# A change to a kernel

A Trainium2 kernel in raw Bass. Each change is traced through the code before it is run; then its result is given, and at the end why.

## The inputs

From the reference program:

~~~python
kernel_name = 'mk_gnn_resnorm_d1_gnn_r8_41c574'
_drawn_inputs = setup_inputs
def setup_inputs(seed: int=0):
    np.random.seed(seed)
    _w = jnp.asarray
    def _rec_inputs():
        import jax
        import jax.numpy as jnp
        _gk = jax.random.key(seed)
        x = -0.0003713 + 1 * jax.random.normal(jax.random.fold_in(_gk, 1), (6250, 128), jnp.float32)
        _s = jax.random.randint(jax.random.fold_in(_gk, 2), (50000,), 0, 6250, jnp.int32)
        _d = jax.random.randint(jax.random.fold_in(_gk, 3), (50000,), 0, 6250, jnp.int32)
        _loop = jnp.arange(6250, dtype=jnp.int32)
        src = jnp.concatenate([_s, _d, _loop])
        dst = jnp.concatenate([_d, _s, _loop])
        _o = jnp.argsort(dst, stable=True)
        src = src[_o]
        dst = dst[_o]
        edge_attr_128 = 9.41057e-06 + 1 * jax.random.normal(jax.random.fold_in(_gk, 12), (106250, 128), jnp.float32)
        return (x, src, dst, edge_attr_128)
    x, src, dst, edge_attr_128 = _rec_inputs()
    def _L0_gnn_setup():
        import jax, jax.numpy as jnp
        import numpy as np
        N_NODES = 12500
        N_EDGES = 200000
        D_NODE = 128
        D_EDGE = 128
        D_GLOB = 16
        D_HID = 256
        N_GRAPHS = 64
        key = jax.random.key(seed)
        ks = jax.random.split(key, 8)
        x = jax.random.normal(ks[0], (N_NODES, D_NODE), dtype=jnp.float32)
        edge_index = jax.random.randint(ks[1], (2, N_EDGES), 0, N_NODES, dtype=jnp.int64)
        edge_attr = jax.random.normal(ks[2], (N_EDGES, D_EDGE), dtype=jnp.float32)
        u = jax.random.normal(ks[3], (N_GRAPHS, D_GLOB), dtype=jnp.float32)
        batch = jnp.sort(jax.random.randint(ks[4], (N_NODES,), 0, N_GRAPHS, dtype=jnp.int64))
        d_in = D_NODE + D_EDGE + D_GLOB
        W1 = jax.random.normal(ks[5], (d_in, D_HID), dtype=jnp.float32) / np.sqrt(d_in)
        b1 = jnp.zeros((D_HID,), dtype=jnp.float32)
        W2 = jax.random.normal(ks[6], (D_HID, D_NODE), dtype=jnp.float32) / np.sqrt(D_HID)
        b2 = jnp.zeros((D_NODE,), dtype=jnp.float32)
        return {'x': x, 'edge_index': edge_index, 'edge_attr': edge_attr, 'u': u, 'batch': batch, 'W1': W1, 'b1': b1, 'W2': W2, 'b2': b2}
    _L0_gnn_all = _L0_gnn_setup()
    _L0_gnn_in = {k: v for k, v in _L0_gnn_all.items() if k in ('u', 'W1', 'b1', 'W2', 'b2')}
    del _L0_gnn_all
    return {'x': x, 'src': src, 'dst': dst, 'edge_attr_128': edge_attr_128, 'L0_gnn_u': _L0_gnn_in['u'], 'L0_gnn_W1': _L0_gnn_in['W1'], 'L0_gnn_b1': _L0_gnn_in['b1'], 'L0_gnn_W2': _L0_gnn_in['W2'], 'L0_gnn_b2': _L0_gnn_in['b2']}
def setup_inputs(seed=0):
    import zlib
    import numpy as np
    out = dict(_drawn_inputs(seed))
    spreads = {'L0_gnn_b1': (0.0, 0.31), 'L0_gnn_b2': (0.0, 0.1)}
    factors = {}
    for name, (base, spread) in spreads.items():
        noise = np.random.default_rng([zlib.crc32(name.encode()), seed]).standard_normal(out[name].shape)
        drawn = base * np.exp(spread * noise) if base else spread * noise
        out[name] = jnp.asarray(drawn.astype(out[name].dtype))
    for name, factor in factors.items():
        out[name] = (out[name] * factor).astype(out[name].dtype)
    return out
~~~

## The kernel

This version passes the check below. Parts that the changes do not touch are left out, as marked.

~~~python
from contextlib import ExitStack
import concourse.bass as bass
from concourse import mybir
ALU = mybir.AluOpType
ACT = mybir.ActivationFunctionType
AX_X = mybir.AxisListType.X
F32 = mybir.dt.float32
I32 = mybir.dt.int32
P = 128
WIN = 32
R = 3
C = 4
ROWS = 128
TILES = C * R
SPAN = 112
EDGES_WIN = R * ROWS
EDGES_GRP = C * EDGES_WIN
SLOTS = 12
PAIR = 2
BUFFERS = 5
AHEAD = 5
IT = 6
BASE_PITCH = 8
BLOCK = 512
J = BLOCK // P
EPS = 1e-5
GEN_TILES = 10
COMPLETE_AT = [6, 12, 18, 24, 30, 36, 40, 46, 52, 58, 60, 64, 66, 67, 68]
SINGLE0 = 66
LATE_LOAD_AT = [2, 3, 4, 5, 7, 8]
LATE_TURN_STEP = [3, 5, 6]
LATE_SUM_STEP = [5, 6, 7]
def gnn_resnorm_kernel(nc: bass.Bass, x: bass.AP, dst: bass.AP, edges: bass.AP, u: bass.AP,
                       w1: bass.AP, b1: bass.AP, w2: bass.AP, b2: bass.AP, out: bass.AP):
    n_nodes, d = x.shape
    n_edges = edges.shape[0]
    d_glob = u.shape[1]
    hid = w1.shape[1]
    m_chunks = hid // P
    assert d == P and hid % P == 0 and w1.shape[0] == 2 * d + d_glob
    full_grp = n_edges // EDGES_GRP
    rest_edges = n_edges - full_grp * EDGES_GRP
    n_grp = full_grp + 1
    rest_wins, part_edges = divmod(rest_edges, EDGES_WIN)
    rest_rows, rest_tiles = divmod(part_edges, R)
    last_wins = rest_wins + 1
    agg_cols = (n_nodes // BLOCK + 1) * BLOCK
    assert rest_wins < C and 0 < rest_tiles and 0 < rest_rows < ROWS
    pad0 = (n_grp - 1) // WIN * WIN
    assert n_grp <= P and agg_cols >= n_nodes - 1 + SPAN
    n_big = 10
    late0 = n_big * BLOCK
    half = BLOCK // 2
    odd0 = late0 + 3 * half
    odd_nodes = n_nodes - odd0 - 2 * P
    odd_cut = odd_nodes // 16 * 16
    assert 0 < odd_nodes < P
    pieces = [(b * BLOCK, P, J) for b in range(n_big)]
    pieces += [(late0 + h * half, P, J // 2) for h in range(3)]
    pieces += [(odd0, odd_nodes, 1), (n_nodes - 2 * P, P, 1), (n_nodes - P, P, 1)]
    n_pieces = len(pieces)
    A, B, C_, ODD, E, END = range(n_big, n_pieces)
    LAST = n_big - 1
    x_slot = [sum(p[2] for p in pieces[:n]) for n in range(n_pieces)]
    x_slots = sum(p[2] for p in pieces)
    complete_at = COMPLETE_AT + [n_grp]
    assert len(complete_at) == n_pieces
    least_at = [(complete_at[n], pieces[n + 1][0]) for n in range(n_pieces - 1)]
    batch_first = list(range(0, SINGLE0, PAIR)) + list(range(SINGLE0, n_grp)) + [n_grp]
    n_batch = len(batch_first) - 1
    def groups(b):
        return range(batch_first[b], batch_first[b + 1])
    hidden_step = [batch_first.index(c) for c in complete_at]
    out_step = [min(h + 1, n_batch) for h in hidden_step]
    y_step = out_step
    moments_step = [o + (n < LAST) for n, o in enumerate(out_step)]
    root_step = [m + 1 for m in moments_step]
    scale_step = root_step
    pool_scaled = range(LAST, E)
    assert all(a < b for a, b in zip(hidden_step, hidden_step[1:])) and hidden_step[END] == n_batch
    made_by = [min(b + 3 + sum(hidden_step[n] <= b for n in range(AHEAD - 2)), n_batch) for b in range(n_batch)]
    late_parts = [(A, B), (C_, ODD), (E, END)]
    turns = sorted([(1 if n == 0 else out_step[n - 1], (n,)) for n in range(n_big)]
                   + list(zip(LATE_TURN_STEP, late_parts)))
    x_order = [n for _, part in turns for n in part]
    turned_at = {part[0]: k for k, (_, part) in enumerate(turns)}
    x_load_at = {1: 0} | {complete_at[n - 1]: n for n in range(1, n_big)}
    hidden_x_step = [max(h - 1, turns[turned_at[n]][0] + 1) for n, h in enumerate(hidden_step[:n_big])]
    last_x_step = hidden_x_step[LAST]
    gen_steps = n_edges // (GEN_TILES * P)
    gen_rest = n_edges - gen_steps * GEN_TILES * P
    assert 0 < gen_rest <= P and GEN_TILES < 2 * TILES
    gen_blocks = agg_cols // BLOCK
    gen_x = n_nodes // P
    gen_odd = n_nodes - gen_x * P
    gen_cut = gen_odd // 16 * 16
    with ExitStack() as ctx:
        def sb(name, shape, dt=F32):
            return ctx.enter_context(nc.sbuf_tensor(name, shape, dt))
        def psum(name, shape):
            return ctx.enter_context(nc.psum_tensor(name, shape, F32))
        def sem(name):
            return ctx.enter_context(nc.semaphore(name))
        edge_ring = sb("edge_ring", [P, SLOTS, TILES, d])
        onehot = sb("onehot", [P, BUFFERS, PAIR * TILES, WIN])
        sums = sb("sums", [P, 2, PAIR, d])
        agg_t = sb("agg_t", [P, agg_cols])
        dst_rows = sb("dst_rows", [P, C, EDGES_WIN], I32)
        local_rows = sb("local_rows", [P, C, EDGES_WIN])
        local_t = sb("local_t", [P, n_grp * TILES])
        base_rows = -(-n_grp // IT)
        base_row = sb("base_row", [1, base_rows * IT], I32)
        bases = sb("bases", [1, base_rows * BASE_PITCH], I32)
        rel = sb("rel", [P, C])
        rel_t = sb("rel_t", [C, P])
        win_row = sb("win_row", [C, 1])
        rel_cols = sb("rel_cols", [P, n_grp])
        to_window = sb("to_window", [C, P])
        place = sb("place", [P, BUFFERS, PAIR, SPAN])
        base_f = sb("base_f", [P, C])
        least_base = sb("least_base", [P, 1])
        late_base = sb("late_base", [P, len(least_at)])
        row_no = sb("row_no", [P, 1])
        viol = sb("viol", [P, 6, C])
        extreme = sb("extreme", [P, 2, C])
        worst = sb("worst", [P, 1])
        worst_row = sb("worst_row", [1, 1])
        flag = sb("flag", [1, 1], I32)
        iota = sb("iota", [P, BLOCK])
        ident = sb("ident", [P, P])
        w1_x = sb("w1_x", [P, hid])
        w1_a = sb("w1_a", [P, hid])
        w1_u = sb("w1_u", [d_glob, hid])
        u_col = sb("u_col", [d_glob, 1])
        b1_col = sb("b1_col", [P, m_chunks])
        bias = sb("bias", [P, m_chunks])
        w2_sb = sb("w2_sb", [P, m_chunks, d])
        b2_rows = sb("b2_rows", [P, d])
        half_b2 = sb("half_b2", [P, d])
        x_all = sb("x_all", [P, x_slots, d])
        x_t = sb("x_t", [P, 2, BLOCK])
        x_t_late = sb("x_t_late", [P, n_nodes - late0])
        x_hid_late = sb("x_hid_late", [P, m_chunks, 2 * half])
# ... lines 144 to 160 left out
        def rows(n, buffer):
            _, p, j = pieces[n]
            return buffer[0:p, x_slot[n]:x_slot[n] + j]
        def hidden_bank(n, m):
            _, p, j = pieces[n]
            if n < n_big:
                return hid_ps[m][:]
            bank, at = {A: (hid_ps[0], 0), B: (hid_ps[1], 0), C_: (keep_ps[0], 0), ODD: (xt_ps, 0),
                        E: (keep_ps[1], 0), END: ((xt_ps, 2 * P), (keep_ps[1], P))[m]}[n]
            return bank[:, at + m * p * j:at + (m + 1) * p * j]
        def late_cols(n):
            node0, p, j = pieces[n]
            return slice(node0 - late0, node0 - late0 + p * j)
        def part_cols(k):
            return slice(late_cols(late_parts[k][0]).start, late_cols(late_parts[k][-1]).stop)
        def hidden_out(n, m):
            _, p, j = pieces[n]
            to = hid_t[:, n % 2, m] if n < n_big else hid_t_late[:, (n - n_big) % 3, m, 0:p * j]
            return to
        def out_bank(n):
            return {B: hid_ps[0], ODD: hid_ps[0], E: hid_ps[1]}.get(n, out_ps)
# ... lines 182 to 249 left out
        PREP_BASE_F, PREP_EXTREME, PREP_VIOL, PREP_WORST_ROW = 2, 3, 4, 5
        rel_at, spread_at, worst_at = (slice(n * P, n * P + n_grp) for n in range(3))
        n_weights = 7
        turned_to = [xt_ps, hid_ps[0], hid_ps[1], keep_ps[0]]
        assert R * n_grp <= BLOCK and len(turned_to) == C
        WORST_STEP = out_step[1] - 2
        CHECK0 = WORST_STEP - 4
        assert out_step[0] < WORST_STEP and CHECK0 >= 0
        n_stores = 2 + (n_pieces - n_big) + 1
        block = ctx.enter_context(nc.Block())
        @block.sync
        def _(sp):
# ... lines 262 to 287 left out
            def load_x(n):
                node0, p, j = pieces[n]
                sp.dma_start(rows(n, x_all).rearrange("p j f -> p (j f)"),
                             x[node0:node0 + p * j, :].rearrange("(p j) f -> p (j f)", j=j)
                             ).then_inc(x_landed[n], 16)
            def load_x_late(k):
                n = A + k
                landed = x_landed[n_big + min(k // 2, 2)]
                if n == ODD:
                    for r0, r1 in ((0, odd_cut), (odd_cut, odd_nodes)):
                        sp.dma_start(x_all[r0:r1, x_slot[n]], x[odd0 + r0:odd0 + r1, :]).then_inc(landed, 16)
                    return
                node0, p, j = pieces[n]
                sp.dma_start(rows(n, x_all).rearrange("p j f -> p (j f)"),
                             x[node0:node0 + p * j, :].rearrange("(p j) f -> p (j f)", j=j)).then_inc(landed, 16)
# ... lines 303 to 313 left out
            def store(n0, n1):
                node0, p, j = pieces[n0]
                nodes = sum(pieces[n][1] * pieces[n][2] for n in range(n0, n1))
                src = x_all[0:p, x_slot[n0]:x_slot[n0] + (n1 - n0) * j].rearrange("p (n j) f -> p n (j f)", j=j)
                to = out[node0:node0 + nodes, :].rearrange("(n p j) f -> p n (j f)", p=p, j=j)
                cut = p if p == P else odd_cut
                sp.dma_start(to[0:cut], src[0:cut]).then_inc(stored, 16)
                if cut < p:
                    sp.dma_start(to[cut:p], src[cut:p]).then_inc(stored, 16)
            def wait_scaled(n):
                if n in pool_scaled:
                    sp.wait_ge(late_normalized, n - pool_scaled.start + 1)
                else:
                    sp.wait_ge(normalized, sum(m not in pool_scaled for m in range(n + 1)))
            wait_scaled(LAST - 1)
            store(0, LAST)
            for n in range(LAST, n_pieces):
                wait_scaled(n)
                store(n, n + 1)
# ... lines 333 to 367 left out
        def _(pool):
# ... lines 369 to 387 left out
            def add_half_b2(k):
                pool.wait_ge(x_turned, k + 1)
                for n in turns[k][1]:
                    _, p, j = pieces[n]
                    xn = rows(n, x_all)
                    nc.gpsimd.tensor_tensor(xn, xn, half_b2[0:p].unsqueeze(1).broadcast_to([p, j, d]),
                                            ALU.add).then_inc(xb_ready, 1)
            def scale_rows(n):
                _, p, j = pieces[n]
                pool.wait_ge(rstd_ready, n + 1)
                for slot in range(x_slot[n], x_slot[n] + j):
                    last = nc.gpsimd.tensor_scalar(x_all[0:p, slot], x_all[0:p, slot], mean_var[0:p, slot, 0:1],
                                                   rstd[0:p, slot:slot + 1], ALU.subtract, ALU.mult)
                last.then_inc(late_normalized, 1)
            for b in range(scale_step[END] + 1):
                for k, (turn_step, _) in enumerate(turns):
                    if turn_step == b:
                        add_half_b2(k)
                for n in pool_scaled:
                    if scale_step[n] == b:
                        scale_rows(n)
        @block.scalar
        def _(act):
# ... lines 411 to 419 left out
            ]
            assert len(loads) == n_weights
            act.dma_start(base_row[0:1, 0:n_grp],
                          dst.rearrange("(o e) -> o e", o=1)[:, 0:n_edges:EDGES_GRP],
# ... lines 424 to 430 left out
                               ps[0:ROWS, 0:R * n_grp].rearrange("p (r g) -> p r g", g=n_grp)).then_inc(local_t_ready, 1)
            def copy_batch(b):
                k = len(groups(b))
                act.wait_ge(group_summed, batch_first[b + 1])
                if b >= 2:
                    act.wait_ge(batch_turned, b - 1)
                w = C * WIN if b < n_batch - 1 else last_wins * WIN
                nc.scalar.copy(sums[0:w, b % 2, 0:k], sum_ps[0:w, 0:k * d].rearrange("s (k f) -> s k f", k=k)
                               ).then_inc(batch_copied, 1)
            def copy_x_t(k):
                part = turns[k][1]
                act.wait_ge(x_turned, k + 1)
                if 2 <= part[0] < n_big:
                    act.wait_ge(hidden_summed, m_chunks * (part[0] - 1))
                at = 0
                for n in part:
                    _, p, j = pieces[n]
                    to = x_t[:, n % 2] if n < n_big else x_t_late[:, late_cols(n)]
                    last = nc.scalar.copy(to.rearrange("f (p j) -> f j p", j=j),
                                          xt_ps[:, at:at + p * j].rearrange("f (j p) -> f j p", j=j))
                    at += p * j
                last.then_inc(x_t_ready, 1)
            def keep_chunk(m):
                act.wait_ge(late_x_summed, m + 1)
                nc.scalar.copy(x_hid_late[:, m], keep_ps[m][:, 0:2 * half]).then_inc(late_x_kept, 1)
            def relu(n):
                _, p, j = pieces[n]
                for m in range(m_chunks):
                    if n < n_big or n == END:
                        act.wait_ge(hidden_summed, m_chunks * n + m + 1)
                    elif n <= B:
                        act.wait_ge(late_added, m_chunks * (n - A) + m + 1)
                    else:
                        act.wait_ge(hidden_summed, m_chunks * (n + 1))
                    if m == 0 and (2 <= n < n_big or n >= n_big + 3):
                        act.wait_ge(out_summed, n - 1 if n < n_big else n - 2)
                    src = x_hid_late[:, m, late_cols(n)] if A <= n <= B else hidden_bank(n, m)
                    nc.scalar.activation(hidden_out(n, m).rearrange("h (j p) -> h j p", j=j),
                                         src.rearrange("h (p j) -> h j p", j=j), ACT.Relu,
                                         bias=bias[:, m:m + 1]).then_inc(hidden_ready, 1)
            def root(n):
                _, p, _ = pieces[n]
                act.wait_ge(moments_ready, n + 1)
                nc.scalar.activation(rows(n, std), rows(n, mean_var)[:, :, 1], ACT.Sqrt,
                                     bias=eps_col[0:p]).then_inc(std_ready, 1)
            for b in range(n_batch):
                copy_batch(b)
                if b == 0:
                    act.wait_ge(weights_landed, 16 * n_weights)
                    nc.scalar.mul(half_b2[:], b2_rows[:], 0.5).then_inc(half_b2_ready, 1)
                if b == 1:
                    act.wait_ge(bias_summed, 1)
                    for m in range(m_chunks):
                        last = nc.scalar.activation(bias[:, m:m + 1], out_ps[:, m:m + 1], ACT.Identity,
                                                    bias=b1_col[:, m:m + 1])
                    last.then_inc(bias_ready, 1)
                    act.wait_ge(bias_ready, 1)
                for n in range(LAST):
                    if root_step[n] == b:
                        root(n)
                for n in range(n_pieces):
                    if hidden_step[n] == b:
                        relu(n)
                for n in range(LAST, E):
                    if root_step[n] == b:
                        root(n)
                if LATE_SUM_STEP[0] == b:
                    for m in range(m_chunks):
                        keep_chunk(m)
                for k, (turn_step, _) in enumerate(turns):
                    if turn_step == b:
                        copy_x_t(k)
            relu(END)
            root(E)
            root(END)
            act.wait_ge(flag_ready, 1)
            general = act.value_load(flag[0:1, 0:1], min_val=0, max_val=1)
            with act.If(general > 0):
                act.wait_ge(gen_start, 1)
                def gen_piece(n, p):
                    act.wait_ge(gen_x_turned, n + 1)
                    nc.scalar.copy(x_t[:, 0, 0:p], xt_ps[:, 0:p]).then_inc(gen_x_t_ready, 1)
                    for m in range(m_chunks):
                        act.wait_ge(gen_hidden_summed, m_chunks * n + m + 1)
                        nc.scalar.activation(hid_t[:, 0, m, 0:p], hid_ps[m][:, 0:p], ACT.Relu,
                                             bias=bias[:, m:m + 1]).then_inc(gen_hidden_ready, 1)
                    act.wait_ge(gen_moments_ready, n + 1)
                    nc.scalar.activation(std[0:p, 0:1], mean_var[0:p, 0, 1:2], ACT.Sqrt,
                                         bias=eps_col[0:p]).then_inc(gen_std_ready, 1)
                with act.Fori(0, gen_x) as n:
                    gen_piece(n, P)
                gen_piece(gen_x, gen_odd)
        @block.vector
        def _(dve):
            nc.vector.memset(dst_rows[pad0:pad0 + WIN].rearrange("g c e -> g (c e)")[:, rest_edges:],
                             n_nodes - 1).then_inc(pad_set, 1)
            if n_grp % IT:
                nc.vector.memset(base_row[0:1, n_grp:], 0)
            nc.vector.memset(eps_col[:], EPS).then_inc(pad_set, 1)
            dve.wait_ge(consts_ready, 1)
            for n, (g, least) in enumerate(least_at):
                last = nc.vector.tensor_scalar(late_base[:, n:n + 1], row_no[:], g - 0.5, float(least),
                                               ALU.is_gt, ALU.mult)
            last.then_inc(pad_set, 1)
            dve.wait_ge(pad_set, 3)
            nc.vector.tensor_reduce(least_base[:], late_base[:], AX_X, ALU.max).then_inc(pad_set, 1)
            dve.wait_ge(bases_landed, 16)
            nc.vector.tensor_scalar(bases[0:1, :].rearrange("o (k i) -> o k i", i=BASE_PITCH)[:, :, 0:IT],
                                    base_row[0:1, :].rearrange("o (k i) -> o k i", i=IT),
                                    float(n_nodes - 1), 0.0, ALU.min, ALU.max).then_inc(prep, 1)
            dve.wait_ge(dst_landed, 48)
            nc.vector.tensor_copy(base_f[0:n_grp], dst_rows[0:n_grp, :, 0]).then_inc(prep, 1)
            dve.wait_ge(prep, PREP_BASE_F)
            nc.vector.tensor_scalar(rel[0:n_grp], base_f[0:n_grp], base_f[0:n_grp, 0:1], None,
                                    ALU.subtract).then_inc(rel_ready, 1)
            for c in range(C):
                nc.vector.tensor_tensor(local_rows[0:n_grp, c], dst_rows[0:n_grp, c],
                                        base_f[0:n_grp, c:c + 1].broadcast_to([n_grp, EDGES_WIN]),
                                        ALU.subtract).then_inc(local_made, 1)
            dve.wait_ge(rel_turned, 1)
            nc.vector.tensor_scalar(rel_t[:, 0:n_grp], out_ps[0:C, rel_at], win_row[:], None,
                                    ALU.subtract).then_inc(rel_t_ready, 1)
            dve.wait_ge(rel_spread, 1)
            nc.vector.tensor_scalar(rel_cols[:], out_ps[:, spread_at], row_no[:], None,
                                    ALU.add).then_inc(rel_cols_ready, 1)
            dve.wait_ge(local_made, C)
            def make_onehot(b):
                g, k = batch_first[b], len(groups(b))
                if b >= BUFFERS:
                    dve.wait_ge(group_summed, batch_first[b - BUFFERS + 1])
                loc = local_t[0:ROWS, g * TILES:(g + k) * TILES].unsqueeze(2).broadcast_to([ROWS, k * TILES, WIN])
                cols = iota[0:ROWS, 0:WIN].unsqueeze(1).broadcast_to([ROWS, k * TILES, WIN])
                nc.vector.tensor_tensor(onehot[0:ROWS, b % BUFFERS, 0:k * TILES], cols, loc,
                                        ALU.is_equal).then_inc(onehot_ready, 1)
            def make_place(b):
                g, k = batch_first[b], len(groups(b))
                if b >= BUFFERS:
                    dve.wait_ge(batch_turned, b - BUFFERS + 1)
                if k == 1:
                    nc.vector.tensor_scalar(place[:, b % BUFFERS, 0], iota[:, 0:SPAN], rel_cols[:, g:g + 1], None,
                                            ALU.is_equal).then_inc(place_ready, 1)
                else:
                    cols = iota[:, 0:SPAN].unsqueeze(1).broadcast_to([P, k, SPAN])
                    at = rel_cols[:, g:g + k].unsqueeze(2).broadcast_to([P, k, SPAN])
                    nc.vector.tensor_tensor(place[:, b % BUFFERS, 0:k], cols, at, ALU.is_equal).then_inc(place_ready, 1)
            loaded = {}
            def load_bases(k):
                n = min(IT, n_grp - k * IT)
                _, vals = nc.values_load_multi_w_load_instructions(
                    bases[0:1, k * BASE_PITCH:k * BASE_PITCH + n], engines=[mybir.EngineType.DVE],
                    min_val=0, max_val=n_nodes - 1,
                    skip_runtime_bounds_check_because="bases were clamped to the nodes on the chip")
                return vals
            def add_batch(b):
                for i, g in enumerate(groups(b)):
                    if g % IT == 0:
                        loaded["bases"] = load_bases(g // IT)
                    if i == 0:
                        dve.wait_ge(batch_turned, b + 1)
                    if g > 0:
                        dve.wait_ge(group_added, g)
                    to = agg_t[:, bass.ds(loaded["bases"][g % IT], SPAN)]
                    nc.vector.tensor_tensor(to, to, turn_ps[:, i * SPAN:(i + 1) * SPAN],
                                            ALU.add).then_inc(group_added, 1)
            def norm_step(n, step):
                _, p, j = pieces[n]
                y_n, stats_n, moments_n = rows(n, x_all), rows(n, stats), rows(n, mean_var)
                std_n, rstd_n = rows(n, std), rows(n, rstd)
                if step == 0:
                    dve.wait_ge(out_summed, n + 1)
                    dve.wait_ge(xb_ready, x_order.index(n) + 1)
                    y_flat = y_n.rearrange("p j f -> p (j f)")
                    nc.vector.scalar_tensor_tensor(
                        out=y_flat, in0=y_flat, scalar=2.0, in1=out_bank(n)[0:p, 0:j * d],
                        op0=ALU.mult, op1=ALU.add).then_inc(y_ready, 1)
                elif step == 1:
                    dve.wait_ge(y_ready, n + 1)
                    for jj in range(j):
                        last = nc.vector.bn_stats(stats_n[:, jj], y_n[:, jj])
                    last.then_inc(stats_ready, 1)
                elif step == 2:
                    dve.wait_ge(stats_ready, n + 1)
                    for jj in range(j):
                        last = nc.vector.bn_aggr(moments_n[:, jj], stats_n[:, jj])
                    last.then_inc(moments_ready, 1)
                elif step == 3:
                    dve.wait_ge(std_ready, n + 1)
                    nc.vector.reciprocal(rstd_n, std_n).then_inc(rstd_ready, 1)
                elif step == 4:
                    dve.wait_ge(rstd_ready, n + 1)
                    for jj in range(j):
                        last = nc.vector.tensor_scalar(y_n[:, jj], y_n[:, jj], moments_n[:, jj, 0:1],
                                                       rstd_n[:, jj:jj + 1], ALU.subtract, ALU.mult)
                    last.then_inc(normalized, 1)
            def add_x_hidden(n):
                dve.wait_ge(hidden_summed, m_chunks * (n + 1))
                if n == A:
                    dve.wait_ge(late_x_kept, m_chunks)
                for m in range(m_chunks):
                    xh = x_hid_late[:, m, late_cols(n)]
                    nc.vector.tensor_tensor(xh, hidden_bank(n, m), xh, ALU.add).then_inc(late_added, 1)
            def check(step):
                if step == 0:
                    nc.vector.tensor_reduce(extreme[0:n_grp, 0], local_rows[0:n_grp], AX_X, ALU.max)
                elif step == 1:
                    nc.vector.tensor_reduce(extreme[0:n_grp, 1], local_rows[0:n_grp], AX_X, ALU.min).then_inc(prep, 1)
                elif step == 2:
                    dve.wait_ge(prep, PREP_EXTREME)
                    dve.wait_ge(pad_set, 4)
                    nc.vector.tensor_scalar(viol[0:n_grp, 0], extreme[0:n_grp, 0], float(WIN - 1), None, ALU.subtract)
                    nc.vector.tensor_scalar(viol[0:n_grp, 1], extreme[0:n_grp, 1], -1.0, None, ALU.mult)
                    nc.vector.tensor_scalar(viol[0:n_grp, 2], base_f[0:n_grp], -1.0, least_base[0:n_grp],
                                            ALU.mult, ALU.add)
                    nc.vector.tensor_scalar(viol[0:n_grp, 3], base_f[0:n_grp], float(n_nodes - 1), None,
                                            ALU.subtract)
                    nc.vector.tensor_scalar(viol[0:n_grp, 4], rel[0:n_grp], float(SPAN - WIN), None, ALU.subtract)
                    nc.vector.tensor_scalar(viol[0:n_grp, 5], rel[0:n_grp], -1.0, None, ALU.mult).then_inc(prep, 1)
                    dve.wait_ge(prep, PREP_VIOL)
                    nc.vector.tensor_reduce(worst[0:n_grp], viol[0:n_grp].rearrange("g v c -> g (v c)"), AX_X,
                                            ALU.max).then_inc(worst_ready, 1)
                elif step == 3:
                    dve.wait_ge(worst_turned, 1)
                    nc.vector.tensor_reduce(worst_row[0:1], out_ps[0:1, worst_at], AX_X,
                                            ALU.max).then_inc(prep, 1)
                    dve.wait_ge(prep, PREP_WORST_ROW)
                    nc.vector.tensor_scalar(flag[0:1], worst_row[0:1], 0.0, None, ALU.is_gt).then_inc(flag_ready, 1)
            dve.wait_ge(local_t_ready, C)
            make_onehot(0)
            dve.wait_ge(rel_cols_ready, 1)
            make_place(0)
            make_onehot(1)
            dve.wait_ge(agg_zeroed, 1)
            for b in range(n_batch):
                if b == WORST_STEP + 1:
                    check(3)
                for n in (A, B):
                    if hidden_step[n] == b:
                        add_x_hidden(n)
                add_batch(b)
                for m in range(made_by[b - 1] if b > 0 else 2, made_by[b]):
                    make_onehot(m)
                    make_place(m - 1)
                if b == n_batch - AHEAD - 1:
                    make_place(n_batch - 1)
                if CHECK0 <= b < CHECK0 + 3:
                    check(b - CHECK0)
                for n in range(END):
                    if y_step[n] == b:
                        norm_step(n, 0)
                    if moments_step[n] == b:
                        norm_step(n, 1)
                        norm_step(n, 2)
                    if scale_step[n] == b:
                        norm_step(n, 3)
                        if n not in pool_scaled:
                            norm_step(n, 4)
            norm_step(E, 3)
            norm_step(E, 4)
            for step in range(5):
                norm_step(END, step)
            general = dve.value_load(flag[0:1, 0:1], min_val=0, max_val=1)
            with dve.If(general > 0):
                dve.wait_ge(gen_start, 1)
                nc.vector.memset(agg_t[:], 0.0).then_inc(gen_zeroed, 1)
                dve.wait_ge(gen_zeroed, 1)
                def gen_match(tiles, tile_rows, t0, rel_count, tiles_before, adds_before):
                    for t in range(tiles):
                        dve.wait_ge(gen_tile_used, tiles_before + t - 1)
                        nc.vector.tensor_scalar(gen_onehot[0:tile_rows, t % 2], iota[0:tile_rows],
                                                gen_rel[0:tile_rows, t0 + t:t0 + t + 1], None,
                                                ALU.is_equal).then_inc(gen_onehot_ready, 1)
                    dve.wait_ge(gen_tile_used, tiles_before + tiles)
                    nc.vector.tensor_scalar(gen_rel[0:tile_rows, t0:t0 + tiles], gen_rel[0:tile_rows, t0:t0 + tiles],
                                            -float(BLOCK), None, ALU.add).then_inc(gen_rel_ready, 1)
                    dve.wait_ge(gen_rel_ready, rel_count)
                    dve.wait_ge(gen_added, adds_before)
                def gen_add(nb):
                    at = agg_t[:, bass.ds(nb * BLOCK, BLOCK)]
                    nc.vector.tensor_tensor(at, at, sum_ps[:, :], ALU.add).then_inc(gen_added, 1)
                dve.wait_ge(gen_landed, 32)
                nc.vector.tensor_copy(gen_rel[0:gen_rest, GEN_TILES:], gen_dst[0:gen_rest, GEN_TILES:]
                                      ).then_inc(gen_rel_ready, 1)
                dve.wait_ge(gen_rel_ready, 1)
                for nb in range(gen_blocks):
                    nc.vector.tensor_scalar(gen_onehot[0:gen_rest, 0], iota[0:gen_rest],
                                            gen_rel[0:gen_rest, GEN_TILES:], None,
                                            ALU.is_equal).then_inc(gen_onehot_ready, 1)
                    dve.wait_ge(gen_tile_used, nb + 1)
                    nc.vector.tensor_scalar(gen_rel[0:gen_rest, GEN_TILES:], gen_rel[0:gen_rest, GEN_TILES:],
                                            -float(BLOCK), None, ALU.add).then_inc(gen_rel_ready, 1)
                    dve.wait_ge(gen_rel_ready, nb + 2)
                    gen_add(nb)
                nbs = gen_blocks
                with dve.Fori(0, gen_steps) as s:
                    dve.wait_ge(gen_landed, 32 * s + 64)
                    nc.vector.tensor_copy(gen_rel[:, 0:GEN_TILES], gen_dst[:, 0:GEN_TILES]).then_inc(gen_rel_ready, 1)
                    with dve.Fori(0, nbs) as nb:
                        n = nbs * s + nb
                        dve.wait_ge(gen_rel_ready, (nbs + 1) * (s + 1) + 1 + nb)
                        gen_match(GEN_TILES, P, 0, (nbs + 1) * (s + 1) + 2 + nb, nbs + GEN_TILES * n, nbs + n)
                        gen_add(nb)
                def gen_piece(n, p, loads):
                    y_n = x_all[0:p, 0]
                    dve.wait_ge(gen_x_landed, 16 * n + 16 * loads)
                    dve.wait_ge(gen_x_turned, n + 1)
                    nc.vector.tensor_tensor(y_n, y_n, half_b2[0:p], ALU.add).then_inc(gen_xb_ready, 1)
                    dve.wait_ge(gen_xb_ready, n + 1)
                    dve.wait_ge(gen_out_summed, n + 1)
                    nc.vector.scalar_tensor_tensor(out=y_n, in0=y_n, scalar=2.0, in1=out_ps[0:p, 0:d],
                                                   op0=ALU.mult, op1=ALU.add).then_inc(gen_y_ready, 1)
                    dve.wait_ge(gen_y_ready, n + 1)
                    nc.vector.bn_stats(stats[0:p, 0], y_n).then_inc(gen_stats_ready, 1)
                    dve.wait_ge(flag_ready, 1)
                    dve.wait_ge(gen_stats_ready, n + 1)
                    nc.vector.bn_aggr(mean_var[0:p, 0], stats[0:p, 0]).then_inc(gen_moments_ready, 1)
                    dve.wait_ge(gen_std_ready, n + 1)
                    nc.vector.reciprocal(rstd[0:p, 0:1], std[0:p, 0:1]).then_inc(gen_rstd_ready, 1)
                    dve.wait_ge(gen_rstd_ready, n + 1)
                    nc.vector.tensor_scalar(y_n, y_n, mean_var[0:p, 0, 0:1], rstd[0:p, 0:1],
                                            ALU.subtract, ALU.mult).then_inc(gen_normalized, 1)
                with dve.Fori(0, gen_x) as n:
# ... lines 752 to 754 left out
        def _(pe):
# ... lines 756 to 767 left out
            def sum_group(b, i, g):
                slot, bank = g % SLOTS, sum_ps[:, i * d:(i + 1) * d]
                pe.wait_ge(edges_landed[slot], 16 * (g // SLOTS + (1 if g < full_grp else rest_wins + 3)))
                for r in range(R):
                    for c in range(C if g < full_grp else last_wins):
                        whole = g < full_grp or c < rest_wins
                        p = ROWS if whole else rest_rows + (r < rest_tiles)
                        last = nc.tensor.matmul(bank[c * WIN:(c + 1) * WIN],
                                                onehot[0:p, b % BUFFERS, i * TILES + c * R + r],
                                                edge_ring[0:p, slot, c * R + r],
                                                start=(r == 0), stop=(r == R - 1))
                last.then_inc(group_summed, 1)
            def sum_batch(b):
                pe.wait_ge(onehot_ready, b + 1)
                for i, g in enumerate(groups(b)):
                    sum_group(b, i, g)
            def turn_batch(b):
                pe.wait_ge(batch_copied, b + 1)
                pe.wait_ge(place_ready, b + 1)
                if b > 0:
                    pe.wait_ge(group_added, batch_first[b])
                w = C * WIN if b < n_batch - 1 else last_wins * WIN
                for i in range(len(groups(b))):
                    last = nc.tensor.matmul(turn_ps[:, i * SPAN:(i + 1) * SPAN], sums[0:w, b % 2, i],
                                            place[0:w, b % BUFFERS, i], start=True, stop=True)
                last.then_inc(batch_turned, 1)
            def turn_x(k):
                part = turns[k][1]
                if part[0] < n_big:
                    pe.wait_ge(x_landed[part[0]], 16)
                else:
                    of = late_parts.index(part)
                    pe.wait_ge(x_landed[n_big + of], 48 if ODD in part else 32)
                if k > 0:
                    pe.wait_ge(x_t_ready, k)
                at = 0
                for n in part:
                    _, p, j = pieces[n]
                    for jj in range(j):
                        last = nc.tensor.transpose(xt_ps[:, at:at + p], x_all[0:p, x_slot[n] + jj], ident[0:p, 0:p])
                        at += p
                last.then_inc(x_turned, 1)
            def sum_x_kept():
                pe.wait_ge(x_t_ready, turned_at[A] + 1)
                for m in range(m_chunks):
                    nc.tensor.matmul(keep_ps[m][:, 0:2 * half], w1_x[:, m * P:(m + 1) * P], x_t_late[:, part_cols(0)],
                                     start=True, stop=True).then_inc(late_x_summed, 1)
            def sum_x_late(n, m, clear):
                nc.tensor.matmul(hidden_bank(n, m), w1_x[:, m * P:(m + 1) * P], x_t_late[:, late_cols(n)],
                                 start=clear, stop=False, skip_group_check=True)
            def sum_hidden_x(n):
                pe.wait_ge(x_t_ready, turned_at[n] + 1)
                if n > 0:
                    pe.wait_ge(hidden_ready, m_chunks * n)
                for m in range(m_chunks):
                    nc.tensor.matmul(hidden_bank(n, m), w1_x[:, m * P:(m + 1) * P], x_t[:, n % 2],
                                     start=True, stop=False)
            def sum_hidden_a(n):
                node0, p, j = pieces[n]
                pe.wait_ge(group_added, complete_at[n])
                if A <= n <= B:
                    pe.wait_ge(hidden_ready, m_chunks * n_big)
                for m in range(m_chunks):
                    if n == END:
                        pe.wait_ge(hidden_ready, m_chunks * (ODD + m + 1))
                    nc.tensor.matmul(hidden_bank(n, m), w1_a[:, m * P:(m + 1) * P], agg_t[:, node0:node0 + p * j],
                                     start=A <= n <= B, stop=True, skip_group_check=n > B).then_inc(hidden_summed, 1)
            def sum_out(n):
                _, p, j = pieces[n]
                if 0 < n <= A:
                    pe.wait_ge(y_ready, n)
                elif n in (B, E):
                    pe.wait_ge(late_added, m_chunks * (1 if n == B else 2))
                elif n > A:
                    pe.wait_ge(y_ready, {C_: A, ODD: B, END: C_}[n] + 1)
                if n == 1:
                    pe.wait_ge(flag_ready, 1)
                pe.wait_ge(hidden_ready, m_chunks * (n + 1))
                for jj in range(j):
                    for m in range(m_chunks):
                        last = nc.tensor.matmul(out_bank(n)[0:p, jj * d:(jj + 1) * d],
                                                hidden_out(n, m)[:, jj * p:(jj + 1) * p],
                                                w2_sb[:, m], start=(m == 0), stop=(m == m_chunks - 1))
                last.then_inc(out_summed, 1)
            pe.wait_ge(local_t_ready, C)
            for b in range(n_batch):
                sum_batch(b)
                for n in range(n_pieces):
                    if n < n_big and hidden_x_step[n] == b:
                        sum_hidden_x(n)
                    if hidden_step[n] == b:
                        sum_hidden_a(n)
                for n in range(END):
                    if out_step[n] == b and n not in range(B, E):
                        sum_out(n)
                turn_batch(b)
                for n in range(B, E):
                    if out_step[n] == b:
                        sum_out(n)
                if b == 1:
                    pe.wait_ge(weights_landed, 16 * n_weights)
                    for m in range(m_chunks):
                        last = nc.tensor.matmul(out_ps[:, m:m + 1], w1_u[:, m * P:(m + 1) * P], u_col[:],
                                                start=True, stop=True)
                    last.then_inc(bias_summed, 1)
                if b == WORST_STEP:
                    pe.wait_ge(worst_ready, 1)
                    pe.wait_ge(y_ready, 1)
                    nc.tensor.transpose(out_ps[0:1, worst_at], worst[0:n_grp, 0:1],
                                        ident[0:n_grp, 0:n_grp]).then_inc(worst_turned, 1)
                for k, (turn_step, _) in enumerate(turns):
                    if turn_step == b:
                        turn_x(k)
                if LATE_SUM_STEP[0] == b:
                    sum_x_kept()
                if LATE_SUM_STEP[1] == b:
                    pe.wait_ge(x_t_ready, turned_at[C_] + 1)
                    pe.wait_ge(late_x_kept, 1)
                    for m in range(m_chunks):
                        sum_x_late(C_, m, m == 0)
                if LATE_SUM_STEP[2] == b:
                    pe.wait_ge(x_t_ready, turned_at[E] + 1)
                    pe.wait_ge(late_x_kept, 2)
                    sum_x_late(E, 0, True)
                    sum_x_late(E, 1, False)
                    sum_x_late(END, 1, False)
                if b == last_x_step:
                    pe.wait_ge(x_t_ready, len(turns))
                    sum_x_late(ODD, 0, True)
                    sum_x_late(ODD, 1, False)
                    sum_x_late(END, 0, False)
            sum_hidden_a(END)
            sum_out(END)
            pe.wait_ge(flag_ready, 1)
            general = pe.value_load(flag[0:1, 0:1], min_val=0, max_val=1)
            with pe.If(general > 0):
                pe.wait_ge(gen_start, 1)
                flat = edge_ring[:].rearrange("p s r f -> p (s r) f")
                nbs = gen_blocks
                pe.wait_ge(gen_zeroed, 1)
                pe.wait_ge(gen_landed, 32)
                for nb in range(nbs):
                    pe.wait_ge(gen_onehot_ready, nb + 1)
                    if nb > 0:
                        pe.wait_ge(gen_added, nb)
                    nc.tensor.matmul(sum_ps[:, :], flat[0:gen_rest, GEN_TILES], gen_onehot[0:gen_rest, 0],
                                     start=True, stop=True).then_inc(gen_tile_used, 1)
                with pe.Fori(0, gen_steps) as s:
                    with pe.Fori(0, nbs) as nb:
                        n = nbs * s + nb
                        pe.wait_ge(gen_landed, 32 * s + 64)
                        pe.wait_ge(gen_added, nbs + n)
                        for t in range(GEN_TILES):
                            pe.wait_ge(gen_onehot_ready, nbs + GEN_TILES * n + (t + 1))
                            nc.tensor.matmul(sum_ps[:, :], flat[:, t], gen_onehot[:, t % 2],
                                             start=(t == 0), stop=(t == GEN_TILES - 1)).then_inc(gen_tile_used, 1)
                pe.wait_ge(gen_added, nbs * (1 + gen_steps))
                def gen_piece(n, p, loads):
                    pe.wait_ge(gen_x_landed, 16 * n + 16 * loads)
                    nc.tensor.transpose(xt_ps[:, 0:p], x_all[0:p, 0], ident[0:p, 0:p]).then_inc(gen_x_turned, 1)
                    pe.wait_ge(gen_x_t_ready, n + 1)
# ... lines 929 to 941 left out
_INS = ["x", "dst", "edge_attr_128", "L0_gnn_u", "L0_gnn_W1", "L0_gnn_b1", "L0_gnn_W2", "L0_gnn_b2"]
def kernel(**inputs):
# ... lines 944 to 949 left out
    for name in _INS:
        a = _np.ascontiguousarray(inputs[name])
        arrays[f"in_{name}_dram"] = a
        args.append(nc.dram_tensor(f"in_{name}_dram", a.shape, _mybir.dt.from_np(a.dtype), kind="ExternalInput").ap())
    shape = _np.shape(inputs["x"])
    args.append(nc.dram_tensor("out_0_dram", shape, _mybir.dt.float32, kind="ExternalOutput").ap())
# ... lines 956 to 959 left out
~~~

## The check

Each version is built for the chip and then run in the instruction-level simulator with its race detector on. The run must end, and the outputs must be finite and agree with the reference within bounds. A version can fail by a data race, a semaphore race, a deadlock, NaN or inf, wrong values, a read of memory that it has not written, or a refusal by the build. The simulator fills memory that was never written with NaN and refuses most reads of bytes that still belong to an earlier tile.

## Change 1, to the kernel above

~~~diff
--- before.py
+++ after.py
@@ -30,6 +30,8 @@
 LATE_LOAD_AT = [2, 3, 4, 5, 7, 8]
 LATE_TURN_STEP = [3, 5, 6]
 LATE_SUM_STEP = [5, 6, 7]
+LATE_OUT_STEP = [31, 33, 34, 36, 36, 37]
+BEFORE_TURN = (0, 3)
 def gnn_resnorm_kernel(nc: bass.Bass, x: bass.AP, dst: bass.AP, edges: bass.AP, u: bass.AP,
                        w1: bass.AP, b1: bass.AP, w2: bass.AP, b2: bass.AP, out: bass.AP):
     n_nodes, d = x.shape
@@ -71,12 +73,15 @@
     def groups(b):
         return range(batch_first[b], batch_first[b + 1])
     hidden_step = [batch_first.index(c) for c in complete_at]
-    out_step = [min(h + 1, n_batch) for h in hidden_step]
+    out_step = [h + 1 for h in hidden_step[:n_big]] + LATE_OUT_STEP
+    before_turn = list(range(n_big)) + [A + n for n in BEFORE_TURN]
+    assert all(h < o for h, o in zip(hidden_step[:END], out_step)) and out_step[END] == n_batch
     y_step = out_step
     moments_step = [o + (n < LAST) for n, o in enumerate(out_step)]
     root_step = [m + 1 for m in moments_step]
     scale_step = root_step
     pool_scaled = range(LAST, E)
+    last_roots = [n for n in range(END) if root_step[n] == n_batch]
     assert all(a < b for a, b in zip(hidden_step, hidden_step[1:])) and hidden_step[END] == n_batch
     made_by = [min(b + 3 + sum(hidden_step[n] <= b for n in range(AHEAD - 2)), n_batch) for b in range(n_batch)]
     late_parts = [(A, B), (C_, ODD), (E, END)]
@@ -491,7 +496,7 @@
                 for n in range(n_pieces):
                     if hidden_step[n] == b:
                         relu(n)
-                for n in range(LAST, E):
+                for n in range(LAST, END):
                     if root_step[n] == b:
                         root(n)
                 if LATE_SUM_STEP[0] == b:
@@ -501,7 +506,8 @@
                     if turn_step == b:
                         copy_x_t(k)
             relu(END)
-            root(E)
+            for n in last_roots:
+                root(n)
             root(END)
             act.wait_ge(flag_ready, 1)
             general = act.value_load(flag[0:1, 0:1], min_val=0, max_val=1)
@@ -667,6 +673,9 @@
                     if hidden_step[n] == b:
                         add_x_hidden(n)
                 add_batch(b)
+                for n in range(END):
+                    if y_step[n] == b:
+                        norm_step(n, 0)
                 for m in range(made_by[b - 1] if b > 0 else 2, made_by[b]):
                     make_onehot(m)
                     make_place(m - 1)
@@ -675,8 +684,6 @@
                 if CHECK0 <= b < CHECK0 + 3:
                     check(b - CHECK0)
                 for n in range(END):
-                    if y_step[n] == b:
-                        norm_step(n, 0)
                     if moments_step[n] == b:
                         norm_step(n, 1)
                         norm_step(n, 2)
@@ -684,8 +691,10 @@
                         norm_step(n, 3)
                         if n not in pool_scaled:
                             norm_step(n, 4)
-            norm_step(E, 3)
-            norm_step(E, 4)
+            for n in last_roots:
+                norm_step(n, 3)
+                if n not in pool_scaled:
+                    norm_step(n, 4)
             for step in range(5):
                 norm_step(END, step)
             general = dve.value_load(flag[0:1, 0:1], min_val=0, max_val=1)
@@ -857,12 +866,12 @@
                         sum_hidden_x(n)
                     if hidden_step[n] == b:
                         sum_hidden_a(n)
-                for n in range(END):
-                    if out_step[n] == b and n not in range(B, E):
+                for n in before_turn:
+                    if out_step[n] == b:
                         sum_out(n)
                 turn_batch(b)
-                for n in range(B, E):
-                    if out_step[n] == b:
+                for n in range(A, END):
+                    if out_step[n] == b and n not in before_turn:
                         sum_out(n)
                 if b == 1:
                     pe.wait_ge(weights_landed, 16 * n_weights)
~~~

### Trace

1. The hunks in order.
 - Constants: adds `LATE_OUT_STEP` and `BEFORE_TURN`.
 - Schedule: rebuilds `out_step`, and so `y_step`, `moments_step`, `root_step` and `scale_step`; adds `before_turn`, an assert and `last_roots`.
 - ACT loop: root range grows from `range(LAST, E)` to `range(LAST, END)` (`std`, `std_ready`).
 - ACT tail: `root(E)` becomes a loop over `last_roots`.
 - DVE loop: `norm_step(n, 0)` moves from after `check` to just after `add_batch(b)` (`x_all`, PSUM out banks, `y_ready`).
 - DVE tail: steps 3 and 4 of E become a loop over `last_roots`.
 - PE loop: which `sum_out` calls stand before and after `turn_batch` (`out_ps`, `hid_ps`, `out_summed`).

2. Numbers. 106250 edges give `full_grp`=69, rest 266, `n_grp`=70. `batch_first` is 0,2,...,64,66,67,68,69,70, so `n_batch`=37. There are 16 pieces: A=10, B=11, C_=12, ODD=13, E=14, END=15. `hidden_step` is 3,6,9,12,15,18,20,23,26,29,30,32,33,34,35,37. The old `out_step` was 4,7,10,13,16,19,21,24,27,30,31,33,34,35,36,37. The new late entries are 31,33,34,36,36,37, so only ODD moves, from 35 to 36. The assert pairs 30<31, 32<33, 33<34, 34<36, 35<36, and `out_step[END]`=37. It holds. A, LAST and `root_step` are all defined before their new uses.

3. Derived steps. `moments_step` is 30 for LAST, then 31,33,34,36,36,37; `root_step` and `scale_step` are 31,32,34,35,37,37,38. `last_roots` = [ODD, E]. `pool_scaled` is 9..13, so ODD is scaled on Pool and E on DVE. `turns` uses only `out_step[0..8]`, which are unchanged; `WORST_STEP`=5, `CHECK0`=1 and `last_x_step`=28 also stay.

4. Is each sum emitted exactly once, with `out_summed` in piece order? `before_turn` = 0..10 and 13. The second loop takes `range(A, END)` minus those: B, C_, E. Order: A at 31, B at 33 and C_ at 34 (both after the turn), ODD at 36 before the turn, E at 36 after it, then END after the loop. `out_summed` reaches 11,12,13,14,15,16 for pieces 10..15, as `dve.wait_ge(out_summed, n + 1)` assumes.

5. Bank reuse for ODD's later sum. ODD and B share `hid_ps[0]`; `sum_out(ODD)` waits `y_ready` 12, B's y at DVE step 33. E uses `hid_ps[1]`, where B's hidden sum lay; it waits `late_added` 4, the DVE reads for A and B. ODD's y read of `hid_ps[0]` may overlap E's matmul into `hid_ps[1]`, a different bank. END writes `out_ps` after `y_ready` 13, C_'s read. No read shares a bank with an unordered write.

6. Hidden buffers. `hid_t_late` slot `(n - n_big) % 3`: A and ODD slot 0, B and E slot 1, C_ and END slot 2. `relu(ODD)` waits `out_summed` 11 (A), `relu(E)` 12 (B), `relu(END)` 13 (C_). No writer follows ODD in slot 0, so holding that data two steps is harmless. END's hidden matmuls write `xt_ps` after `hidden_ready` 28 and `keep_ps[1]` after 30, which are the relus of ODD and E.

7. Could the moved `norm_step(n, 0)` block DVE while PE needs something DVE makes later in that step? For before-turn pieces, `add_batch(b)` has already waited `batch_turned` b+1, behind `sum_out` on PE.
 - B at 33: PE after `turn_batch(33)` needs `late_added` 2 and `hidden_ready` 24, from ACT step 32 and `add_x_hidden(B)` at DVE step 32. Done earlier.
 - C_ at 34: `y_ready` 11 and `hidden_ready` 26 from step 33.
 - E at 36: `hidden_ready` 30 from ACT step 35.
 `made_by` is b+6 capped at 37 from step 9, so all onehots exist by step 31, and `make_place(36)` is at 37-5-1=31. Nothing PE needs before those sums stands behind the moved wait.

8. Early trips. Step 4: piece 0's sum precedes `turn_batch(4)`; `xb_ready` 1 comes from Pool's turn 0, on `x_turned` 1. Then step 5's worst transpose waits `y_ready` 1, and step 7's `sum_out(1)` waits `y_ready` 1 and `flag_ready` 1, after `check(3)` at step 6. A middle trip, step 16: piece 4's y follows `add_batch(16)`; its sum at PE step 16 needs only `hidden_ready` 10 (ACT step 15), `y_ready` 4 and earlier matmuls.

9. Moments at step 36. Both y are issued first: `y_ready` 14 then 15. `norm_step(ODD, 1)` waits 14, then step 2 waits `stats_ready` 14; E follows with 15. Could the wait for 14 be met by E's increment? Both come from one engine, whose queue the Trainium skill (PSUM page) calls strict FIFO, and ODD's comes first. `moments_ready` then reaches 14 and 15.

10. Tail. ACT after the loop: `relu(END)`, `root(ODD)`, `root(E)`, `root(END)`. `relu(END)` needs `sum_hidden_a(END)`, which needs `group_added` 70 from `add_batch(36)`, ahead of every tail wait on DVE. `std_ready` then counts 14,15,16. DVE does step 3 of ODD, steps 3 and 4 of E (waits `rstd_ready` 15), then all of END. END's y waits `out_summed` 16, and `sum_out(END)` needs only `hidden_ready` 32 and `y_ready` 13. No cycle closes.

11. Could the widened root range issue E twice? `root_step[E]`=37 is never reached by b ≤ 36, and ODD's 37 likewise; each is rooted once, in `last_roots`. C_ is rooted at 35 behind `moments_ready` 13, which DVE gives at 34; DVE's `norm_step(C_, 3)` at 35 waits for that root, and `relu(E)` ahead of it needs `group_added` 68, reached at DVE step 34.

12. Pool and SP. Pool's loop runs to 38 and includes ODD at 37; it waits `rstd_ready` 14 and touches only ODD's slots of `x_all`, `mean_var` and `rstd`, while DVE works on E and END. SP expects `late_normalized` 5 for ODD, `normalized` 10 for E and 11 for END. Pool's increments run 9..13 and DVE's 0..8, E, END. The counts agree.

13. Weighing. The left-out SP, Pool and PE lines are not decisive for the changed places. The change is a reordering with all per-piece counts kept. The riskiest new access is DVE's y read for E at step 36, right behind a sum PE issues after `turn_batch(36)`; `dve.wait_ge(out_summed, n + 1)` orders it, and that sum depends only on earlier steps. The arithmetic is unchanged, so values should hold. The forecast is a pass.

Verdict before the run: it passes the check (chance of passing: 93 in 100).

### Result

The version passed the check.

## Why change 1 passed

A near version deadlocked:

~~~text
DeadlockException: Deadlock detected!
simulate(): machine quiescent with 9 timeline(s) still parked — deadlock:
  Core 0: DVE waits for ACT, ACT waits for DVE.
  The program has branches, so an instruction said to be still to come may never run.
  Core 0: DVE is stuck at I-1735 (Reciprocal, kernel.py:622): std_ready (Sem165) is 14 and must be >= 15. ACT I-636 (Activation, kernel.py:478) would add 1, but ACT is stuck at it.
  Core 0: ACT is stuck at I-636 (Activation, kernel.py:478): moments_ready (Sem164) is 15 and must be >= 16. DVE I-1744 (BNStatsAggregate, kernel.py:618) would add 1, but comes 5 instructions after I-1735, where DVE is stuck.
[cut]
~~~

From that version to this one:

~~~diff
--- before.py
+++ after.py
@@ -82,4 +82,5 @@
     scale_step = root_step
     pool_scaled = range(LAST, E)
+    last_roots = [n for n in range(END) if root_step[n] == n_batch]
     assert all(a < b for a, b in zip(hidden_step, hidden_step[1:])) and hidden_step[END] == n_batch
     made_by = [min(b + 3 + sum(hidden_step[n] <= b for n in range(AHEAD - 2)), n_batch) for b in range(n_batch)]
@@ -496,5 +497,5 @@
                     if hidden_step[n] == b:
                         relu(n)
-                for n in range(LAST, E):
+                for n in range(LAST, END):
                     if root_step[n] == b:
                         root(n)
@@ -506,5 +507,6 @@
                         copy_x_t(k)
             relu(END)
-            root(E)
+            for n in last_roots:
+                root(n)
             root(END)
             act.wait_ge(flag_ready, 1)
@@ -690,6 +692,8 @@
                         if n not in pool_scaled:
                             norm_step(n, 4)
-            norm_step(E, 3)
-            norm_step(E, 4)
+            for n in last_roots:
+                norm_step(n, 3)
+                if n not in pool_scaled:
+                    norm_step(n, 4)
             for step in range(5):
                 norm_step(END, step)
~~~

The place most easily broken is the tail of the ACT and DVE queues. `LATE_OUT_STEP` moves ODD from step 35 to 36, so `root_step` of ODD becomes 37, equal to `n_batch`. Neither engine's loop over b, ending at 36, reaches it. In the kernel before the change ODD's `root_step` was 36, inside the loop, and of the pieces before END only E needed a tail call.

`last_roots` collects every piece before END whose root falls on `n_batch`: ODD and E. ACT then roots ODD, E, END and `std_ready` counts 14, 15, 16. DVE takes step 3 of ODD and E, and step 4 of E.

The near version kept `root(E)` alone and `norm_step(E, 3)`, `norm_step(E, 4)`. ODD's root was never issued, so E's root made `std_ready` 14, while `dve.wait_ge(std_ready, n + 1)` for E asks 15. That is I-1735 in the message. ACT had gone on to `root(END)`, I-636, waiting for `moments_ready` 16, which DVE's BNStatsAggregate I-1744 behind I-1735 would give.

The rule comes from the code: each wait on `moments_ready` and `std_ready` counts pieces in order, so every piece must be issued once, in order. The widened `range(LAST, END)` alone issues nothing more here, since E's step 37 is never reached.

On a chip. No chip run of this version is shown, and a pass in the simulator leaves that open.

The trace in hindsight. The forecast was right. Steps 3 and 10 decided it: `last_roots` is ODD and E, and `std_ready` then counts 14, 15, 16. Step 11 showed that neither piece is rooted in the loop. Step 7 is false on the source of two counts. The first is in "`y_ready` 11 and `hidden_ready` 26 from step 33": `y_ready` 11 is A's y, issued at DVE step 31; only `hidden_ready` 26 comes from step 33. The second is in its line for B: `late_added` 2 is reached by `add_x_hidden(A)` at DVE step 30, while `add_x_hidden(B)` at step 32 makes 3 and 4, which `relu(B)` waits for. Its conclusion stands. The passing run also settles the trace's doubts about the moved `norm_step(n, 0)` and the reused PSUM banks, in the simulator. No step rested on left-out lines.

To carry over. When a schedule constant moves a piece to a later step, check that every loop keyed on that step still reaches it and that the hand-written tail calls cover what falls past the end, since waits that count pieces hang on one missing increment.
